# A change to a kernel

A Trainium2 kernel in raw Bass for eight cores. Each change is traced through the code before it is run; then its result is given, and at the end why.

## The inputs

The reference program's inputs, by name, type and shape, before any split over the cores:

~~~text
x: float32 [8, 256, 128]
ctx_1024: float32 [8, 256, 128]
g_xattn: float32 [4]
g_ffn: float32 [4]
L0_xattn_igate_kernel: float32 [384, 4]
L0_xattn_igate_bias: float32 [4]
L0_xattn_fgate_kernel: float32 [384, 4]
L0_xattn_fgate_bias: float32 [4]
L0_xattn_rms_scale: float32 [32]
L0_ffn_router_w: float32 [128, 8]
L0_ffn_w1: float32 [8, 128, 512]
L0_ffn_b1: float32 [8, 512]
L0_ffn_w2: float32 [8, 512, 128]
L0_ffn_b2: float32 [8, 128]
L0_ffn_gamma: float32 [8, 128]
L0_ffn_beta: float32 [8, 128]
L1_xattn_Wq: float32 [128, 128]
L1_xattn_Wk: float32 [128, 128]
L1_xattn_Wv: float32 [128, 128]
L1_ffn_router_w: float32 [32, 128]
L1_ffn_router_bias: float32 [32]
L1_ffn_gate_w: float32 [32, 128, 128]
L1_ffn_up_w: float32 [32, 128, 128]
L1_ffn_down_w: float32 [32, 128, 128]
L1_ffn_sgate_w: float32 [512, 128]
L1_ffn_sup_w: float32 [512, 128]
L1_ffn_sdown_w: float32 [128, 512]
L2_xattn_Wq: float32 [128, 128]
L2_xattn_Wkv: float32 [16, 128]
L2_xattn_Wc: float32 [128, 128]
L2_ffn_q_w: float32 [128, 128]
L2_ffn_q_b: float32 [128]
L2_ffn_k_w: float32 [128, 64]
L2_ffn_k_b: float32 [64]
L2_ffn_v_w: float32 [128, 64]
L2_ffn_v_b: float32 [64]
L2_ffn_o_w: float32 [128, 128]
L2_ffn_o_b: float32 [128]
L2_ffn_router_w: float32 [128, 8]
L2_ffn_router_b: float32 [8]
L2_ffn_w1: float32 [8, 128, 256]
L2_ffn_b1: float32 [8, 256]
L2_ffn_w2: float32 [8, 256, 128]
L2_ffn_b2: float32 [8, 128]
L3_xattn_Wq: float32 [128, 128]
L3_xattn_bq: float32 [128]
L3_xattn_Wk: float32 [128, 128]
L3_xattn_bk: float32 [128]
L3_xattn_Wv: float32 [128, 128]
L3_xattn_bv: float32 [128]
L3_ffn_gate_w: float32 [8, 128]
L3_ffn_lb_bias: float32 [8]
L3_ffn_w1: float32 [8, 128, 128]
L3_ffn_w2: float32 [8, 128, 128]
L3_ffn_cfc: float32 [128, 128]
L3_ffn_cproj: float32 [128, 128]
~~~

## The kernel

This version passes the check below. Parts that the changes do not touch are left out, as marked.

~~~python
from contextlib import ExitStack
import numpy as np
import concourse.bass as bass
from concourse import mybir
F32 = mybir.dt.float32
F16 = mybir.dt.float16
BF16 = mybir.dt.bfloat16
U32 = mybir.dt.uint32
ALU = mybir.AluOpType
ACT = mybir.ActivationFunctionType
X_AXIS = mybir.AxisListType.X
CORES = 8
P = 128
N, D = 256, 128
T = N // P
NHEAD = 16
BLK = 32
HG = P // BLK
GROUPS = NHEAD // HG
NEG = -1e30
BIG = 3e38
LN_EPS = 1e-5
SHIFT = 1024.0
G_SCALE = 1024.0
W_SCALE = 64.0
WARM = (0, 9, 10, 9, 8, 2, 9, 13)
WARM_TURNED = (0, 3, 2, 3, 2, 2, 2, 3)
WARM_OUT = (4, 1)
WARM_UP = 8
PIECE = 1024
RING = 4
class Steps:
    def __init__(self, sem):
        self.sem, self.n = sem, 0
    def inc(self, ins):
        ins.then_inc(self.sem, 1)
        self.n += 1
    def link(self, eng, ins):
        ins.then_inc(self.sem, 1)
        self.n += 1
        eng.wait_ge(self.sem, self.n)
class Ctx:
    pass
def ln_vector(nc, k, dve, i, prep=()):
    st = k.dve_steps
    for t in range(T):
        ins = nc.vector.bn_stats(k.stats[:, t, :], k.x[:, t, :])
        st.inc(ins)
    dve.wait_ge(st.sem, st.n)
    for t in range(T):
        ins = nc.vector.bn_aggr(k.mv[:, t, :], k.stats[:, t, :])
# ... lines 52 to 60 left out
def ln_std(nc, k, act, i):
    act.wait_ge(k.ln_var, i + 1)
    nc.scalar.activation(k.std[:, :], k.mv[:, :, 1], ACT.Sqrt, bias=k.ln_eps[:, 0:1]).then_inc(k.ln_std, 1)
def warm_up(nc, k, products, bank=5):
    for _ in range(products):
        nc.tensor.matmul(k.ps[:, bank, :], k.shift_zeros[:, 0:P], k.shift_zeros[:, :], start=True, stop=True)
def ln_tensor(nc, k, pe, i, prep=(), after=None):
    for p in prep:
        p.tensor(pe)
    if after is not None:
        pe.wait_ge(after, 8)
    if WARM[i]:
        warm_up(nc, k, WARM[i])
    for t in range(T):
        pe.wait_ge(k.ln_xn, T * i + t + 1)
        nc.tensor.transpose(k.ps[:, 7, t * P:(t + 1) * P], k.xn[:, t, :], k.ident).then_inc(k.ln_tp, 1)
    if WARM_TURNED[i]:
        warm_up(nc, k, WARM_TURNED[i])
def ln_scalar(nc, k, act, i, prep=()):
    for p in prep:
        p.scalar(act)
    if i:
        ln_std(nc, k, act, i)
    act.wait_ge(k.ln_tp, T * (i + 1))
    nc.scalar.activation(k.xnT[:, :], k.ps[:, 7, 0:N], ACT.Copy).then_inc(k.ln_T, 1)
class Loads:
    def __init__(self, nc, k):
        self.k = k
        self.s = {n: k.sem("in_" + n) for n in ("x", "early", "ctx", "first", "first_rows", "consts", "l0f_aux", "l0f_dn", "l1x", "l1f_dn", "gating", "l2x",
                                                "l2m", "l3x", "l2f_dn", "l3f_dn")}
        self.s_piece = [k.sem(f"in_piece{i}") for i in range(RING)]
        self.s_hi, self.s_lo = k.sem("piece_hi"), k.sem("piece_lo")
        self.pieces = []
        for tag in ("l0f", "l1f", "l2f", "l3f"):
            cols = k.d[tag + "_up"].shape[1]
            for a in range(0, cols, PIECE):
                self.pieces.append((tag, a, min(PIECE, cols - a), k.up_at[tag] + a))
        self.first = {tag: [p[0] for p in self.pieces].index(tag) for tag in ("l0f", "l1f", "l2f", "l3f")}
    def whole(self, nc, sp, name, dst, src):
        sp.dma_start(dst[:, :], src).then_inc(self.s[name], 16)
    def piece(self, nc, sp, p):
        tag, a, n, _ = self.pieces[p]
        if p >= RING:
            sp.wait_ge(self.s_lo, p - RING + 1)
        sp.dma_start(self.k.ring[:, p % RING, 0:n], self.k.d[tag + "_up"][:, a:a + n]).then_inc(self.s_piece[p % RING], 16)
    def make_hi(self, nc, act, p, part=0, parts=1):
        _, _, n, at = self.pieces[p]
        if part == 0:
            act.wait_ge(self.s_piece[p % RING], 16 * (p // RING + 1))
        a, b = n * part // parts, n * (part + 1) // parts
        piece = self.k.ring[:, p % RING, a:b]
        nc.scalar.activation(self.k.w_hi[:, at + a:at + b], piece, ACT.Copy, scale=W_SCALE)
        ins = nc.scalar.activation(piece, piece, ACT.Copy, scale=W_SCALE)
        if part == parts - 1:
            ins.then_inc(self.s_hi, 1)
    def make_lo(self, nc, pool, p, parts=1):
        _, _, n, at = self.pieces[p]
        pool.wait_ge(self.s_hi, p + 1)
        for part in range(parts):
            a, b = n * part // parts, n * (part + 1) // parts
            ins = nc.gpsimd.tensor_tensor(self.k.w_lo[:, at + a:at + b], self.k.ring[:, p % RING, a:b], self.k.w_hi[:, at + a:at + b],
                                          ALU.subtract)
        ins.then_inc(self.s_lo, 1)
    def need(self, pe, tag, col):
        pe.wait_ge(self.s_lo, self.first[tag] + col // PIECE + 1)
# ... lines 126 to 153 left out
def mlstm(nc, k, prep):
    NH, HD = 4, 32
    W3 = N + P
    SCALE = float(1.0 / np.sqrt(HD))
# ... lines 158 to 175 left out
    L = k.loads
# ... lines 177 to 179 left out
    def tensor(pe):
# ... lines 181 to 192 left out
        pe.wait_ge(k.ln_T, 1)
        nc.tensor.matmul(gates, wg[:, 0, :], k.xnT[:, :], start=False, stop=True).then_inc(s_g, 1)
        def scores(r):
            hs = slice(HD * r, HD * (r + 1))
            st = k.ps[:, r, :]
            nc.tensor.matmul(st[:, 0:N], k.ctxT[hs, 0:P], k.xnT[hs, :], start=True, stop=True)
            nc.tensor.matmul(st[:, N:W3], k.ctxT[hs, P:N], k.xnT[hs, P:N], start=True, stop=True).then_inc(s_st, 1)
        def mask(r):
            nc.tensor.matmul(lg_bank(r)[:, 0:W3], k.identb[:, :], k.cmask[:, :], start=True, stop=False, skip_group_check=True)
        def log_decay(r):
            lg = lg_bank(r)
            sel = k.head_row[0:NH, r * P:(r + 1) * P]
            nc.tensor.matmul(lg[:, 0:N], sel, ntop, start=False, stop=False, skip_group_check=True)
            nc.tensor.matmul(lg[:, N:W3], sel, ntop[:, P:N], start=False, stop=True, skip_group_check=True).then_inc(s_lg, 1)
        def weigh(r):
            pe.wait_ge(s_c, r + 1)
            c = cT[r % 2]
            nc.tensor.matmul(out[:, 0, r, :], c[:, 0:P], Vm[:, 0, r, :], start=True, stop=True)
            nc.tensor.matmul(out[:, 1, r, :], c[:, P:N], Vm[:, 0, r, :], start=True, stop=False)
            nc.tensor.matmul(out[:, 1, r, :], c[:, N:W3], Vm[:, 1, r, :], start=False, stop=True).then_inc(s_o, 1)
        def turn(i, src):
            for t in range(T):
                at = NH * (2 * i + t)
                ins = nc.tensor.transpose(cols_psum[:, at:at + NH], src[:, t * P:(t + 1) * P], k.ident[0:NH, 0:NH])
            ins.then_inc(s_tp, 1)
# ... lines 218 to 239 left out
    def scalar(act):
        st = k.act_steps
        nc.scalar.preload_act_table_set("sqrt_and_others")
        act.wait_ge(k.s_eps, 1)
        ln_std(nc, k, act, 0)
        act.wait_ge(s_ctp, 1)
        nc.scalar.activation(k.ctxT[:, :], k.ps[:, 5, 0:N], ACT.Copy).then_inc(s_ctx, 1)
        ln_scalar(nc, k, act, 0)
        nc.scalar.preload_act_table_set("natural_log_exp_and_others")
        act.wait_ge(s_abs, 1)
        st.link(act, nc.scalar.activation(e1, e1, ACT.Exp))
        nc.scalar.activation(soft, e1, ACT.Ln, bias=1.0).then_inc(s_soft, 1)
        nc.scalar.preload_act_table_set("exp_and_others")
        nc.scalar.activation(k.tanh_g[:, :], k.g_all, ACT.Tanh).then_inc(k.s_tanh, 1)
        act.wait_ge(s_top, 1)
        nc.scalar.activation(em, m_, ACT.Exp, scale=-1.0).then_inc(s_em, 1)
        act.wait_ge(s_cols, 1)
        for r in range(NH):
            act.wait_ge(s_lg, r + 1)
            if r >= 2:
                act.wait_ge(s_c, r - 1)
            lg = lg_bank(r)
            nc.scalar.activation(dT[r % 2][:, 0:N], lg[:, 0:N], ACT.Exp, bias=aT[:, 0, r:r + 1])
            nc.scalar.activation(dT[r % 2][:, N:W3], lg[:, N:W3], ACT.Exp, bias=aT[:, 1, r:r + 1]).then_inc(s_d, 1)
            if r:
                L.make_hi(nc, act, r - 1)
        L.make_hi(nc, act, NH - 1)
        nc.scalar.preload_act_table_set("sqrt_and_others")
        act.wait_ge(L.s["consts"], 16)
        prep.scalar(act)
    def pool(pool):
        pool.wait_ge(L.s["ctx"], 16)
        nc.gpsimd.tensor_copy(Vm[:, :, :, 0:HD], k.ctx[:, :, :].rearrange("p t (h e) -> p t h e", h=NH)).then_inc(s_v, 1)
        for p in range(2):
            L.make_lo(nc, pool, p)
        pool.wait_ge(s_ss, 1)
        nc.gpsimd.tensor_tensor(ss, ss, k.mhalf[:, 0:T * NH], ALU.pow).then_inc(s_rs, 1)
# ... lines 277 to 328 left out
class Feed:
    def __init__(self, nc, k, tag, ln, E, K, kind, router, bias=None, guard=None):
        self.nc, self.k, self.tag, self.ln, self.E, self.K, self.kind = nc, k, tag, ln, E, K, kind
        self.router, self.bias, self.guard = router, bias, guard
        self.s_xh, self.s_xl, self.s_logits, self.s_arg, self.s_exp, self.s_G = k.feed_sems
        self.at = ("l0f", "l1f", "l2f", "l3f").index(tag) + 1
        E, K = self.E, self.K
        cut = lambda at, n: k.misc[:, at:at + T * n].rearrange("p (t e) -> p t e", t=T)
        self.pick, self.left = cut(0, E + 8), cut(96, E + 8)
        self.raw, self.ex, self.mask, self.pm = [cut(192 + 64 * i, E) for i in range(4)]
        self.top, self.one = cut(448, 8), k.misc[:, 464:464 + T]
        self.logits = k.ps[:, 7, N:N + T * E].rearrange("p (t e) -> p t e", t=T)
    def inputs_scalar(self, act, prep=()):
        nc, k = self.nc, self.k
        for p in prep:
            p.scalar(act)
        ln_std(nc, k, act, self.ln)
        act.wait_ge(k.ln_tp, T * (self.ln + 1))
        nc.scalar.activation(k.xh[:, :], k.ps[:, 7, 0:N], ACT.Copy).then_inc(self.s_xh, 1)
        nc.scalar.activation(k.xnT[:, :], k.ps[:, 7, 0:N], ACT.Copy).then_inc(k.ln_T, 1)
        nc.scalar.preload_act_table_set("exp_and_others")
    def inputs_vector(self, dve):
        dve.wait_ge(self.k.ln_T, self.ln + 1)
        self.nc.vector.tensor_tensor(self.k.xl[:, :], self.k.xnT[:, :], self.k.xh[:, :], ALU.subtract).then_inc(self.s_xl, 1)
    def logits_tensor(self, pe, ready, count):
        nc, k = self.nc, self.k
        pe.wait_ge(ready, count)
        for t in range(T):
            ins = nc.tensor.matmul(self.logits[:, t, :], k.xnT[:, t * P:(t + 1) * P], self.router, start=True, stop=True)
        ins.then_inc(self.s_logits, 1)
    def exp_scalar(self, act):
        act.wait_ge(self.s_arg, self.at)
        if self.kind == "sigmoid":
            self.nc.scalar.activation(self.ex, self.raw, ACT.Exp, scale=-1.0).then_inc(self.s_exp, 1)
        else:
            self.nc.scalar.activation(self.ex, self.ex, ACT.Exp).then_inc(self.s_exp, 1)
    def pads_vector(self, dve):
        self.nc.vector.memset(self.pick[:, :, self.E:], BIG)
    def pick_vector(self, dve):
        nc, st, E, K = self.nc, self.k.dve_steps, self.E, self.K
# ... lines 369 to 385 left out
        st.link(dve, nc.vector.tensor_tensor(self.mask, logits, self.left[:, :, 0:E], ALU.not_equal))
    def weigh_vector(self, dve, midway=None, scale=1.0):
        nc, k, st, E = self.nc, self.k, self.k.dve_steps, self.E
        one, ex, pm = self.one, self.ex, self.pm
# ... lines 390 to 406 left out
        st.link(dve, nc.vector.reciprocal(one, one))
        nc.vector.scalar_tensor_tensor(k.G[:, :, 0:E], pm, scale, by_token, ALU.mult, ALU.mult).then_inc(self.s_G, 1)
        dve.wait_ge(self.s_G, self.at)
    def up(self, pe, out, col):
        nc, k = self.nc, self.k
        at = k.up_at[self.tag] + col
        for n, (w, x) in enumerate(((k.w_hi, k.xh), (k.w_lo, k.xh), (k.w_hi, k.xl))):
            ins = nc.tensor.matmul(out, w[:, at:at + P], x[:, :], start=(n == 0), stop=(n == 2))
        return ins
def normed_experts(nc, k, ln, prep=()):
# ... lines 417 to 420 left out
    H = [k.P32[:, i, :].rearrange("p (f n) -> p f n", f=NF) for i in range(R)]
# ... lines 422 to 431 left out
    bank = lambda e, b: k.ps[:, b, 0:N]
# ... lines 433 to 439 left out
        def downs(e):
            pe.wait_ge(s_act, NF * (e + 1))
            if e == 0:
                pe.wait_ge(L.s["l0f_dn"], 16)
            if e >= R:
                pe.wait_ge(s_R, e - R + 1)
            for t in range(T):
                for b in range(NF):
                    w2 = k.dn[tag][:, (e * NF + b) * P:(e * NF + b + 1) * P]
                    ins = nc.tensor.matmul(down(e)[:, t, :], H[e % R][:, b, t * P:(t + 1) * P], w2, start=(b == 0), stop=(b == NF - 1))
            ins.then_inc(s_dn, 1)
# ... lines 451 to 469 left out
    def scalar(act):
        f.inputs_scalar(act, prep)
        f.exp_scalar(act)
        for e in range(E):
            if e >= R:
                act.wait_ge(s_dn, e - R + 1)
            for b in range(NF):
                i = e * NF + b
                act.wait_ge(s_up, i + 1)
                nc.scalar.activation(H[e % R][:, b, :], k.ps[:, b, 0:N], ACT.Gelu, bias=b1[:, i:i + 1],
                                     scale=1.0 / W_SCALE).then_inc(s_act, 1)
                if i % 2:
                    L.make_hi(nc, act, 4 + i // 8, i // 2 % 4, 4)
            if e == 2:
                act.wait_ge(s_gtp, 1)
                nc.scalar.activation(gT, k.ps[0:E, 6, 0:N], ACT.Copy).then_inc(s_gT, 1)
        nc.scalar.preload_act_table_set("sqrt_and_others")
    def pool(pool):
        pool.wait_ge(L.s["l0f_aux"], 16)
        pool.wait_ge(k.ln_xn, T * (ln + 1))
        def residual(e):
            if e >= 2:
                pool.wait_ge(s_R, e - 1)
            nc.gpsimd.tensor_tensor(xb[e % 2], k.xn[:, :, :], b2[:, e * D:(e + 1) * D].unsqueeze(1).to_broadcast([P, T, D]),
                                    ALU.add).then_inc(s_xb, 1)
# ... lines 495 to 526 left out
        def weighted(e):
            dve.wait_ge(s_rs, e + 1)
            st.link(dve, nc.vector.tensor_tensor(fw[e % 2], frs[e % 2], k.G[:, :, e:e + 1].rearrange("p t e -> p (t e)"), ALU.mult))
            for t in range(T):
                if e == 0:
                    ins = nc.vector.tensor_scalar(acc[:, t, :], Z[0][:, t, :], fw[0][:, t:t + 1], None, ALU.mult)
                else:
                    ins = nc.vector.scalar_tensor_tensor(acc[:, t, :], Z[e % 2][:, t, :], fw[e % 2][:, t:t + 1], acc[:, t, :],
                                                         ALU.mult, ALU.add)
            st.link(dve, ins)
# ... lines 537 to 546 left out
class Gated:
    LAGS = {"swiglu": (5, 4, 4), "gelu": (3, 2, 1), "relu2": (4, 4, 4)}
# ... lines 549 to 566 left out
    def cols(self, u):
        return N * (2 if self.kind == "gelu" else len(self.units[u]))
    def gated_before(self, u):
        return sum(1 for v in range(u) if v not in self.shared)
    def banks(self, u):
        es = self.units[u]
        if self.kind == "swiglu":
            return [(2 * (u % 2), [2 * e for e in es]), (2 * (u % 2) + 1, [2 * e + 1 for e in es])]
        return [(u % 4, [2 * es[0], 2 * es[0] + 1] if self.kind == "gelu" else es)]
    def downs(self, u):
        es = self.units[u]
        return [(2 * es[0] + i, i) for i in range(2)] if self.kind == "gelu" else [(e, i) for i, e in enumerate(es)]
    def steps(self):
        return range(len(self.units) + self.LAG)
# ... lines 581 to 628 left out
    def shared_experts(self):
        return [e for u in self.shared for e in self.units[u]]
# ... lines 631 to 639 left out
        for bank, blocks in banks:
# ... lines 641 to 643 left out
    def turn_gates(self, pe):
        nc, k = self.nc, self.k
        pe.wait_ge(self.s_parts, self.at)
        for t in range(T):
            ins = nc.tensor.transpose(self.GTp[:, t * P:(t + 1) * P], k.G2[:, t, :], k.identh)
        if self.b2 is not None:
            for t in range(T):
                ins = nc.tensor.transpose(k.ps[0:8, 5, t * P:(t + 1) * P], k.G[:, t, 0:8], k.ident)
        ins.then_inc(self.s_Gtp, 1)
    def scalar(self, act):
        nc, k, f, U = self.nc, self.k, self.f, len(self.units)
        f.exp_scalar(act)
        per = len(self.banks(0))
        for s in self.steps():
            if s < U:
                bank, n = self.banks(s)[0][0], self.cols(s)
                act.wait_ge(self.s_up, per * s + 1)
                if self.kind == "gelu":
                    if s >= self.RAW:
                        act.wait_ge(self.s_h, s - self.RAW + 1)
                    for i in range(2):
                        b = self.units[s][0] * 2 + i
                        nc.scalar.activation(self.raw[s % self.RAW][:, i * N:(i + 1) * N], k.ps[:, bank, i * N:(i + 1) * N],
                                             ACT.Gelu, bias=self.b1[:, b:b + 1], scale=1.0 / W_SCALE).then_inc(self.s_act, 1)
                else:
                    if s >= 2:
                        act.wait_ge(self.s_raw, s - 1)
                    nc.scalar.activation(self.sg[s % 2][:, 0:n], k.ps[:, bank, 0:n],
                                         ACT.Silu if self.kind == "swiglu" else ACT.Relu, scale=1.0 / W_SCALE).then_inc(self.s_act, 1)
            if s == self.turn[1]:
                act.wait_ge(self.s_Gtp, self.at)
                ins = nc.scalar.activation(k.GT2[0:64, :], self.GTp, ACT.Copy)
                if self.b2 is not None:
                    ins = nc.scalar.activation(k.GTf[0:8, :], k.ps[0:8, 5, 0:N], ACT.Copy, scale=1.0 / G_SCALE)
                ins.then_inc(self.s_GT, 1)
            for p in [p for at, p in self.make if at == s]:
                k.loads.make_hi(nc, act, p)
        if self.done is None:
            nc.scalar.preload_act_table_set("sqrt_and_others")
    def pool(self, pool):
        for _, p in self.make:
            self.k.loads.make_lo(self.nc, pool, p)
    def hidden(self, dve, u):
        nc, k, n = self.nc, self.k, self.cols(u)
        dve.wait_ge(self.s_act, u + 1)
        dve.wait_ge(self.s_up, len(self.banks(0)) * (u + 1))
        if u >= self.RAW and u - self.RAW in self.shared:
            dve.wait_ge(self.s_dn, u - self.RAW + 1)
        nc.vector.scalar_tensor_tensor(self.raw[u % self.RAW][:, 0:n], k.ps[:, self.banks(u)[-1][0], 0:n],
                                       1.0 / W_SCALE if u in self.shared else 1.0 / W_SCALE / G_SCALE,
                                       self.sg[u % 2][:, 0:n], ALU.mult, ALU.mult).then_inc(self.s_raw, 1)
# ... lines 695 to 712 left out
    def split_gates(self, dve):
        nc, k, st, E = self.nc, self.k, self.k.dve_steps, self.f.E
        G, hi, lo = k.G[:, :, 0:E], k.G2[:, :, 0:E], k.G2[:, :, 32:32 + E]
        st.link(dve, nc.vector.tensor_copy(hi, G))
        nc.vector.tensor_tensor(lo, G, hi, ALU.subtract).then_inc(self.s_parts, 1)
    def vector(self, dve):
        nc, k, f, st, U = self.nc, self.k, self.f, self.k.dve_steps, len(self.units)
# ... lines 720 to 730 left out
        for s in self.steps():
# ... lines 732 to 734 left out
            if 0 <= u < U and u not in self.shared:
                self.gate(dve, u)
        dve.wait_ge(self.s_dn, U + (self.b2 is not None))
        for t in range(T):
            y, x, tanh = self.y[:, t, :], k.x[:, t, :], k.tanh_g[:, self.gi:self.gi + 1]
# ... lines 740 to 749 left out
    def tensor(pe):
        ln_tensor(nc, k, pe, ln, prep)
        g.tensor(pe)
    def scalar(act):
        g.f.inputs_scalar(act, prep)
        g.scalar(act)
    def pool(pool):
        g.pool(pool)
    def vector(dve):
        ln_vector(nc, k, dve, ln, prep)
        g.f.pads_vector(dve)
        g.f.inputs_vector(dve)
        g.vector(dve)
    return dict(tensor=tensor, scalar=scalar, gpsimd=pool, vector=vector)
def values_psum(k, a, bank, t):
    return k.ps[:, bank, t * P:t * P + NHEAD * a.dv].rearrange("p (h e) -> p h e", e=a.dv)
def values_copy(nc, k, a, bank):
    for t in range(T):
        ins = nc.scalar.activation(a.V[:, t, :, 0:a.dv], values_psum(k, a, bank, t), ACT.Copy)
    return ins
class ContextKeys:
    def __init__(self, nc, k, a, part, bank):
        self.nc, self.k, self.a, self.part, self.bank = nc, k, a, part, bank
        self.s_p, self.s_hi, self.s_packed = a.key_sems[:3]
        self.groups = [(g, k.ps[:, bank, c:c + N]) for g, c in ((2 * part, 0), (2 * part + 1, N))] if part < 2 else None
# ... lines 775 to 787 left out
    def scalar(self, act):
        nc, k, a = self.nc, self.k, self.a
        act.wait_ge(self.s_p, self.part + 1)
        if self.groups:
            if a.bias is not None:
                act.wait_ge(a.s_sb, 1)
            if self.part:
                act.wait_ge(self.s_packed, 1)
            for g, kk in self.groups:
                hi = k.hi[:, 4 + g % 2, :]
                if a.bias is None:
                    ins = nc.scalar.activation(hi, kk, ACT.Identity, bias=k.shift_rows)
                else:
                    ins = nc.scalar.activation(hi, kk, ACT.Identity, bias=a.signed[:, 4 + g:5 + g], scale=a.sign_k)
        else:
            ins = values_copy(nc, k, a, self.bank)
        ins.then_inc(self.s_hi, 1)
    def vector(self, dve):
        nc, k, a = self.nc, self.k, self.a
        if not self.groups:
            return
        dve.wait_ge(self.s_hi, self.part + 1)
        if a.after is not None:
            dve.wait_ge(a.after.s_place, a.PLACED)
# ... lines 812 to 818 left out
class ContextChoice:
    def __init__(self, nc, k, a, biased, banks):
        self.nc, self.k, self.a, self.biased, self.banks = nc, k, a, biased, banks
        self.s_p, self.s_hi = k.sem("choice_projected"), k.sem("choice_hi")
        self.kv = k.ps[:, banks[1], 0:T * 16].rearrange("p (t e) -> p t e", t=T)
    def tensor(self, pe):
        nc, k, a = self.nc, self.k, self.a
        pe.wait_ge(k.loads.s[a.in_sem], 16)
        for t in range(T):
            nc.tensor.matmul(self.kv[:, t, :], k.ctxT[:, t * P:(t + 1) * P], a.w["kv"], start=True, stop=True)
        nc.tensor.matmul(k.ps[:, self.banks[0], 0:N], a.w["full"], k.ctxT[:, :], start=True, stop=True).then_inc(self.s_p, 1)
    def spread(self, part):
        return self.k.Kc[:, :, :].rearrange("p t (j r) -> p t j r", j=HG)[:, :, :, 2 + 8 * part:10 + 8 * part]
    def keys(self):
        return self.kv[:, :, 0:8].unsqueeze(2).to_broadcast([P, T, HG, 8])
    def scalar(self, act):
        nc, k = self.nc, self.k
        act.wait_ge(k.s_fill, 3)
        act.wait_ge(self.s_p, 1)
        for part in (0, 2):
            nc.scalar.activation(self.spread(part), self.keys(), ACT.Copy)
        nc.scalar.activation(k.Vc[:, :, 0, :], self.kv[:, :, 8:16], ACT.Copy).then_inc(self.s_hi, 1)
        nc.scalar.activation(k.choice[:, :], k.ps[:, self.banks[0], 0:N], ACT.Copy).then_inc(self.s_hi, 1)
    def vector(self, dve):
        nc, k = self.nc, self.k
        dve.wait_ge(self.s_hi, 1)
        nc.vector.tensor_tensor(self.spread(1), self.keys(), self.spread(0), ALU.subtract)
        nc.vector.tensor_tensor(k.Vc[:, :, 1, :], self.kv[:, :, 8:16], k.Vc[:, :, 0, :], ALU.subtract)
        for a in self.biased:
            dve.wait_ge(k.loads.s[a.in_sem], 16)
            nc.vector.tensor_scalar(a.signed[:, 0:4], a.bias[:, 0:4], a.sign_q, None, ALU.mult)
            nc.vector.tensor_scalar(a.signed[:, 4:8], a.bias[:, 4:8], a.sign_k, k.shift_rows, ALU.mult, ALU.add).then_inc(a.s_sb, 1)
class Attention:
    DMA_PLACES = (1, 2)
    PLACED = 16 * NHEAD
    UNITS = 2 * GROUPS
    def __init__(self, nc, k, n, tag, ln, kd, dv, scale, w, K, V, in_sem, keys, bias=None, bias_v=None, done=None):
        self.done, self.after = done, None
        self.nc, self.k, self.n, self.tag, self.ln, self.kd, self.dv, self.scale = nc, k, n, tag, ln, kd, dv, scale
        self.w, self.K, self.V, self.in_sem, self.keys, self.bias, self.bias_v = w, K, V, in_sem, keys, bias, bias_v
        self.own, self.mqa = keys == "own", keys == "chosen"
        self.sign_q, self.sign_k = [k.signs[:, c:c + 1] for c in ((0, 1) if kd == 8 else (2, 3))]
        (self.s_pj, self.s_hi, self.s_prep, self.s_mx, self.s_rd, self.s_nm, self.s_mt, self.s_qa, self.s_st, self.s_ex,
         self.s_pv, self.s_ot, self.s_otp) = k.attention_sems
        self.b_pj = self.b_hi = self.b_prep = self.b_nm = self.b_mt = self.b_qa = self.b_pv = self.b_ot = GROUPS * n
        self.b_mx = self.b_rd = NHEAD * n
        self.b_st = self.b_ex = self.UNITS * n
        if bias is not None:
            self.s_sb, self.signed = k.sem(f"{tag}_signed_bias"), k.signed[:, 8 * (n % 2):8 * (n % 2) + 8]
        if keys == "ctx":
            self.key_sems = [k.sem(f"{tag}_keys_{n}") for n in ("projected", "hi", "packed", "placed")]
            self.s_place = self.key_sems[3]
            self.s_places = [self.s_place] * GROUPS
        if self.own:
            self.s_places = {g: k.sem(f"{tag}_keys_placed{g}") for g in self.DMA_PLACES}
            self.s_v, self.s_vc = [k.sem(f"{tag}_values{x}") for x in ("", "_copied")]
        if self.mqa:
            self.select_sems()
        self.OT = [k.ps[:, 6 + g % 2, 0:N] for g in range(GROUPS)]
        self.OS = [k.PL_f32[:, g * N:(g + 1) * N] for g in range(GROUPS)]
        self.O = k.ps[:, 2:4, :].rearrange("p t (h e) -> p t h e", h=NHEAD)
        self.MT = [k.ps[:, b, N:N + P].bitcast(F16) for b in (6, 6, 7, 6)]
        self.mx = k.small[:, 0:16].rearrange("p (r t j) -> p r t j", r=2, t=T)
        self.rs = k.small[:, 16:16 + T * NHEAD].rearrange("p (t h) -> p t h", t=T)
        self.attn = k.attn[:, :, 0:NHEAD * dv].rearrange("p t (h e) -> p t h e", h=NHEAD)
    def head(self, j):
        return slice(BLK * j, BLK * (j + 1))
    def place_keys(self, nc, sp):
        k = self.k
        sp.wait_ge(k.s_fill, 3)
        for g in self.DMA_PLACES if self.own else range(GROUPS):
            if self.own:
                sp.wait_ge(self.s_prep, self.b_prep + g + 1)
            else:
                sp.wait_ge(self.key_sems[2], g // 2 + 1)
            for j in range(HG):
                sp.dma_start(k.KZ[self.head(j), g, j, :], self.K[self.head(j), g, :]).then_inc(self.s_places[g], 16)
    def group_keys(self, g):
        return 0 if self.mqa else g
    def q_psum(self, g):
        return self.k.ps[:, (7, 5, 4, 7)[g], 0:N]
    def k_psum(self, g):
        return self.k.ps[:, (7, 5, 4, 7)[g], N:2 * N]
    def proj(self, pe, g):
        nc, k = self.nc, self.k
        if g == 3:
            pe.wait_ge(self.s_prep, self.b_prep + 1)
            if self.own:
                pe.wait_ge(self.s_vc, 1)
        ins = nc.tensor.matmul(self.q_psum(g), self.w["q"][:, g * P:(g + 1) * P], k.xnT[:, :], start=True, stop=True)
        if self.own:
            ins = nc.tensor.matmul(self.k_psum(g), self.w["k"][:, g * P:(g + 1) * P], k.xnT[:, :], start=True, stop=True)
        ins.then_inc(self.s_pj, 1)
    def own_values(self, pe):
        nc, k, nv = self.nc, self.k, NHEAD * self.dv
        pe.wait_ge(self.s_prep, self.b_prep + 1)
        for t in range(T):
            out = k.ps[:, 7, t * P:t * P + nv]
            nc.tensor.matmul(out, k.xnT[:, t * P:(t + 1) * P], self.w["v"][:, 0:nv], start=True, stop=False)
            ins = nc.tensor.matmul(out, k.ones[0:1, :], self.bias_v[0:1, 0:nv], start=False, stop=True)
        ins.then_inc(self.s_v, 1)
    def max_scores(self, pe, g, js):
        nc, k = self.nc, self.k
        pe.wait_ge(self.s_prep, self.b_prep + g + 1)
        if self.keys == "ctx" and g == 0 and js[0] == 0:
            pe.wait_ge(self.s_place, self.PLACED)
        if self.own and g in self.DMA_PLACES and js[0] == 0:
            pe.wait_ge(self.s_places[g], 16 * HG)
        for j in js:
            if 4 * g + j >= 2:
                pe.wait_ge(self.s_rd, self.b_rd + 4 * g + j - 1)
            for t in range(T):
                ins = nc.tensor.matmul(k.ps[:, j % 2, t * N:(t + 1) * N], k.Qs[:, g, t * P:(t + 1) * P],
                                       k.KZ[:, self.group_keys(g), j, :], start=True, stop=True)
            ins.then_inc(self.s_mx, 1)
    def turn(self, pe, g):
        nc, k = self.nc, self.k
        pe.wait_ge(self.s_nm, self.b_nm + g + 1)
        if g:
            pe.wait_ge(self.s_qa, self.b_qa + g)
        if g == 3:
            pe.wait_ge(self.s_ot, self.b_ot + 1)
        for t in range(T):
            ins = nc.tensor.transpose(self.MT[g][:, t * P:(t + 1) * P], k.NM[:, g % 2, t, :], k.identh)
        ins.then_inc(self.s_mt, 1)
    def scores_T(self, pe, u):
# ... lines 945 to 947 left out
        if g:
            pe.wait_ge(self.s_ex, self.b_ex + u - 1)
        elif hc == 1:
            pe.wait_ge(self.s_prep, self.b_prep + 3)
        for jj in range(2):
            keys = k.KZ[:, self.group_keys(g), 2 * hc + jj, :]
            for t in range(T):
                ins = nc.tensor.matmul(k.ps[:, 2 + 2 * hc + jj, t * N:(t + 1) * N], keys[:, t * P:(t + 1) * P],
                                       k.Qaug[:, g % 2, :], start=True, stop=True)
        ins.then_inc(self.s_st, 1)
    def weigh(self, pe, g):
        nc, k = self.nc, self.k
        pe.wait_ge(self.s_ex, self.b_ex + 2 * g + 2)
        if g >= 2:
            pe.wait_ge(self.s_ot, self.b_ot + g - 1)
        at = 2 * (g % 2)
        probs = k.P32[:, at:at + 2, :].rearrange("p u (j s q) -> p (u j) s q", j=2, s=T)
        for s in range(T):
            for j in range(HG):
                ins = nc.tensor.matmul(self.OT[g][self.head(j), :], self.V[:, s, 0 if self.mqa else HG * g + j, :], probs[:, j, s, :],
                                       start=(s == 0), stop=(s == T - 1))
        ins.then_inc(self.s_pv, 1)
    def turn_out(self, pe, g):
        nc, k = self.nc, self.k
        pe.wait_ge(self.s_ot, self.b_ot + g + 1)
        for t in range(T):
            ins = nc.tensor.transpose(k.ps[:, 2 + t, g * P:(g + 1) * P], self.OS[g][:, t * P:(t + 1) * P], k.ident)
        if g == GROUPS - 1:
            ins.then_inc(self.s_otp, 1)
    def tensor(self, pe):
        nc, k = self.nc, self.k
        pe.wait_ge(self.k.loads.s[self.in_sem], 16)
        pe.wait_ge(self.k.loads.s["gating"], 16)
        pe.wait_ge(self.k.ln_T, self.ln + 1)
        if self.own:
            pe.wait_ge(self.k.s_fill, 4)
        if self.mqa:
            self.score_context(pe)
        for g in range(2 if self.keys == "ctx" else 3):
            self.proj(pe, g)
        if self.mqa:
            self.choose(pe)
        self.max_scores(pe, 0, (0, 1))
        if self.keys == "ctx":
            self.proj(pe, 2)
        self.max_scores(pe, 0, (2, 3))
        if self.own:
            self.own_values(pe)
        else:
            self.proj(pe, 3)
            self.max_scores(pe, 1, (0, 1))
        for u in range(self.UNITS):
            g, hc = u // 2, u % 2
            if hc == 0:
                self.turn(pe, g)
                if (1 if self.own else 0) < g < GROUPS - 1:
                    self.max_scores(pe, g + 1, (2,))
            self.scores_T(pe, u)
            if self.own and u < 4:
                if u == 1:
                    self.max_scores(pe, 1, range(HG))
                    self.proj(pe, 3)
                if u == 2:
                    self.max_scores(pe, 2, (0, 1))
                if u == 3:
                    self.max_scores(pe, 2, (2, 3))
                    self.weigh(pe, 0)
                    self.max_scores(pe, 3, (0, 1))
                continue
            if hc == 0 and g + 1 < GROUPS:
                self.max_scores(pe, g + 1, (3,) if g else (2, 3))
            if hc == 1 and g >= 1:
                self.weigh(pe, g - 1)
            if hc == 1 and g + 2 < GROUPS:
                self.max_scores(pe, g + 2, (0, 1))
        pe.wait_ge(self.s_ex, self.b_ex + self.UNITS - 1)
        for g in range(GROUPS - 1):
            self.turn_out(pe, g)
        self.weigh(pe, GROUPS - 1)
        self.turn_out(pe, GROUPS - 1)
    def proj_hi(self, act, g):
        nc, k = self.nc, self.k
        act.wait_ge(self.s_pj, self.b_pj + g + 1)
        if self.bias is not None and g == 0:
            act.wait_ge(self.s_sb, 1)
        if self.bias is None:
            ins = nc.scalar.activation(k.hi[:, g, :], self.q_psum(g), ACT.Copy)
        else:
            ins = nc.scalar.activation(k.hi[:, g, :], self.q_psum(g), ACT.Identity, bias=self.signed[:, g:g + 1], scale=self.sign_q)
        if self.own:
            if g >= 2:
                act.wait_ge(self.s_prep, self.b_prep + g - 1)
            ins = nc.scalar.activation(k.hi[:, 4 + g % 2, :], self.k_psum(g), ACT.Identity, bias=self.signed[:, 4 + g:5 + g], scale=self.sign_k)
        ins.then_inc(self.s_hi, 1)
    def scalar(self, act):
        nc, k = self.nc, self.k
        for g in range(2 if self.keys == "ctx" else 3):
            self.proj_hi(act, g)
        nc.scalar.preload_act_table_set("exp_and_others")
        if self.mqa:
            self.choice_scalar(act)
        if self.own:
            act.wait_ge(self.s_v, 1)
            values_copy(nc, k, self, 7).then_inc(self.s_vc, 1)
        for g in range(2 if self.keys == "ctx" else 3, GROUPS):
            if not (self.own and g == 3):
                self.proj_hi(act, g)
        for u in range(self.UNITS):
            act.wait_ge(self.s_st, self.b_st + u + 1)
            if u >= 4:
                act.wait_ge(self.s_pv, self.b_pv + u // 2 - 1)
            hc = u % 2
            s = k.ps[:, 2 + 2 * hc:4 + 2 * hc, :].rearrange("p a b -> p (a b)")
            nc.scalar.activation(k.P32[:, u % 4, :], s, ACT.Exp, scale=self.scale).then_inc(self.s_ex, 1)
            if self.own and u == 1:
                self.proj_hi(act, 3)
            if u in (3, 5):
                self.copy_out(act, u // 2 - 1)
        self.copy_out(act, 2)
        self.copy_out(act, 3)
        nc.scalar.preload_act_table_set("sqrt_and_others")
    def copy_out(self, act, g):
        act.wait_ge(self.s_pv, self.b_pv + g + 1)
        self.nc.scalar.activation(self.OS[g], self.OT[g], ACT.Copy).then_inc(self.s_ot, 1)
    def pack(self, dve, g):
        nc, k = self.nc, self.k
        dve.wait_ge(self.s_hi, self.b_hi + g + 1)
        if self.bias is None:
            ins = nc.vector.scalar_tensor_tensor(k.Qs[:, g, :], k.hi[:, g, :], self.sign_q, self.q_psum(g), ALU.mult, ALU.add)
        else:
            ins = nc.vector.scalar_tensor_tensor(k.Qs[:, g, :], self.q_psum(g), self.bias[:, g:g + 1], k.hi[:, g, :], ALU.add, ALU.add)
        if self.own:
            ins = nc.vector.scalar_tensor_tensor(self.K[:, g, :], self.k_psum(g), self.bias[:, 4 + g:5 + g],
                                                 k.hi[:, 4 + g % 2, :], ALU.add, ALU.add)
            if g not in self.DMA_PLACES:
                k.dve_steps.link(dve, ins)
            for j in range(0 if g in self.DMA_PLACES else HG):
                ins = nc.vector.tensor_copy(k.KZ[self.head(j), g, j, :], self.K[self.head(j), g, :])
        if self.mqa and g == 0:
            for j in range(2, HG):
                ins = nc.vector.tensor_copy(k.KZ[self.head(j), 0, j, :], self.chosen_keys[self.head(j), :])
        ins.then_inc(self.s_prep, 1)
    def maxima(self, dve, g, js):
        nc, k = self.nc, self.k
        for j in js:
            dve.wait_ge(self.s_mx, self.b_mx + 4 * g + j + 1)
            nc.vector.tensor_reduce(self.mx[:, g % 2, :, j], k.ps[:, j % 2, :].rearrange("p (t n) -> p t n", t=T), X_AXIS,
                                    ALU.max).then_inc(self.s_rd, 1)
    def shifts(self, dve, g):
        nc, k, st = self.nc, self.k, self.k.dve_steps
        dve.wait_ge(self.s_rd, self.b_rd + 4 * g + 4)
        if g >= 2:
            dve.wait_ge(self.s_mt, self.b_mt + g - 1)
        nm = k.NM[:, g % 2, :, :].rearrange("p t (j r) -> p t j r", r=BLK)
        full = k.small[:, 56:64].rearrange("p (t j) -> p t j", t=T)
        for out in (full, nm[:, :, :, 0]):
            ins = nc.vector.tensor_scalar(out, self.mx[:, g % 2, :, :], -1.0 / SHIFT, None, ALU.mult)
        st.link(dve, ins)
        nc.vector.tensor_tensor(nm[:, :, :, 1], full, nm[:, :, :, 0], ALU.subtract).then_inc(self.s_nm, 1)
    def shift_q(self, dve, g):
        nc, k = self.nc, self.k
        dve.wait_ge(self.s_mt, self.b_mt + g + 1)
        if g >= 2:
            dve.wait_ge(self.s_st, self.b_st + 2 * g - 2)
        nc.vector.tensor_tensor(k.Qaug[:, g % 2, :], self.MT[g], k.Qs[:, g, :], ALU.add).then_inc(self.s_qa, 1)
    def vector(self, dve):
        nc, k, st, dv = self.nc, self.k, self.k.dve_steps, self.dv
        if self.mqa:
            self.choice_vector(dve)
        self.pack(dve, 0)
        if self.own:
            self.maxima(dve, 0, (0, 1))
        self.pack(dve, 1)
        self.maxima(dve, 0, range(2 if self.own else 0, HG))
        for g in range(GROUPS):
            self.shifts(dve, g)
            if g == 0:
                self.pack(dve, 2)
            elif g + 1 < GROUPS and not (g == 1 and self.own):
                self.maxima(dve, g + 1, (0,))
            self.shift_q(dve, g)
            if g == 0:
                if not self.own:
                    self.pack(dve, 3)
                self.maxima(dve, 1, range(HG))
            elif g == 1 and self.own:
                self.pack(dve, 3)
                self.maxima(dve, 2, range(HG))
            elif g + 1 < GROUPS:
                self.maxima(dve, g + 1, range(1, HG))
        dve.wait_ge(self.s_otp, self.n + 1)
        st.link(dve, nc.vector.reciprocal(self.rs, self.O[:, :, :, dv]))
        ins = nc.vector.tensor_tensor(self.attn, self.O[:, :, :, 0:dv], self.rs.unsqueeze(3).to_broadcast([P, T, NHEAD, dv]), ALU.mult)
        if self.done is not None:
            ins.then_inc(self.done, 1)
        else:
            st.link(dve, ins)
    def select_sems(self):
        k, tag = self.k, self.tag
        self.s_score, self.s_oh, self.s_ohtp, self.s_ohT, self.s_sel, self.s_chosen = [
            k.sem(f"{tag}_{x}") for x in ("context_scores", "onehot", "onehot_tp", "onehot_T", "selected", "chosen")]
        as_f16 = lambda u: k.P32[:, u, 0:N].bitcast(F16)
        self.oh = as_f16(0).rearrange("p (t m) -> p t m", t=T)
        self.ohT = as_f16(1).rearrange("p (m q) -> p m q", m=T)
        self.chosen_keys = k.ps[:, 1, 0:N]
        self.ohTp = k.ps[:, 6, 0:N].bitcast(F16)
    def score_context(self, pe):
        nc, k = self.nc, self.k
        for t in range(T):
            nc.tensor.matmul(k.ps[:, 2 + t, 0:N], k.xnT[:, t * P:(t + 1) * P], k.choice[:, :], start=True, stop=True).then_inc(self.s_score, 1)
    def choose(self, pe):
        nc, k = self.nc, self.k
        pe.wait_ge(self.s_oh, 1)
        for m in range(T):
            for t in range(T):
                ins = nc.tensor.transpose(self.ohTp[:, m * N + t * P:m * N + (t + 1) * P], self.oh[:, t, m * P:(m + 1) * P], k.identh)
        ins.then_inc(self.s_ohtp, 1)
        pe.wait_ge(self.s_ohT, 1)
# ... lines 1166 to 1175 left out
    def choice_scalar(self, act):
        nc, k = self.nc, self.k
        act.wait_ge(self.s_ohtp, 1)
        nc.scalar.activation(k.P32[:, 1, 0:N].bitcast(F16), self.ohTp, ACT.Copy).then_inc(self.s_ohT, 1)
        act.wait_ge(self.s_sel, 1)
        for j in range(2):
            nc.scalar.activation(k.KZ[self.head(j), 0, j, :], self.chosen_keys[self.head(j), :], ACT.Copy)
        act.wait_ge(self.s_sel, 2)
        nc.scalar.activation(self.V[:, :, 0, 0:8], k.ps[:, 0, 0:T * 8].rearrange("p (t e) -> p t e", t=T),
                             ACT.Copy).then_inc(self.s_chosen, 1)
    def choice_vector(self, dve):
        nc, k, st = self.nc, self.k, self.k.dve_steps
# ... lines 1188 to 1203 left out
    def tensor(pe):
        ln_tensor(nc, k, pe, a.ln, prep, after)
        a.tensor(pe)
    def scalar(act):
        ln_scalar(nc, k, act, a.ln, prep)
        a.scalar(act)
    def pool(pool):
        if pieces:
            pool.wait_ge(a.s_nm, a.b_nm + 1)
        for p in pieces:
            k.loads.make_lo(nc, pool, p, 4)
    def vector(dve):
        ln_vector(nc, k, dve, a.ln, prep)
        a.vector(dve)
        k.dve_steps.link(dve, nc.vector.scalar_tensor_tensor(k.x[:, :, :], k.attn[:, :, :], k.tanh_g[:, add:add + 1], k.x[:, :, :],
                                                             ALU.mult, ALU.add))
    return dict(tensor=tensor, scalar=scalar, gpsimd=pool, vector=vector)
def projected_attention_stage(nc, k, a, add, w_out, later, prep=()):
# ... lines 1222 to 1236 left out
    def scalar(act):
        ln_scalar(nc, k, act, a.ln, prep)
        a.scalar(act)
        act.wait_ge(s_tp, 1)
        nc.scalar.activation(k.attnT[:, :], k.ps[:, 0, 0:N], ACT.Copy).then_inc(s_T, 1)
    def pool(pool):
        nc.gpsimd.memset(later.V[:, :, :, later.dv:later.dv + 1], 1.0)
        nc.gpsimd.memset(later.V[:, :, :, later.dv + 1:BLK], 0.0).then_inc(k.s_fill, 1)
    def vector(dve):
        ln_vector(nc, k, dve, a.ln, prep)
        a.vector(dve)
        dve.wait_ge(s_o, 1)
        k.dve_steps.link(dve, nc.vector.scalar_tensor_tensor(k.x[:, :, :], k.ps[:, 1, 0:N].rearrange("p (t d) -> p t d", t=T),
                                                             k.tanh_g[:, add:add + 1], k.x[:, :, :], ALU.mult, ALU.add))
    return dict(tensor=tensor, scalar=scalar, gpsimd=pool, vector=vector)
class Latent:
    def __init__(self, nc, k, a, w_out, b_out):
        self.nc, self.k, self.a, self.w_out, self.b_out = nc, k, a, w_out, b_out
        self.s_at = a.done
        self.s_tp, self.s_T, self.s_o, self.s_out = [k.sem(f"{a.tag}_{n}") for n in ("attn_tp", "attn_T", "projected", "tokens_T")]
        self.rows = NHEAD * a.dv
def latent_stage(nc, k, lat, g, prep=()):
    a, rows = lat.a, lat.rows
    def tensor(pe):
        ln_tensor(nc, k, pe, a.ln, prep)
        a.tensor(pe)
        warm_up(nc, k, WARM_OUT[0])
        pe.wait_ge(lat.s_at, 1)
        for t in range(T):
            ins = nc.tensor.transpose(k.ps[0:rows, 0, t * P:(t + 1) * P], k.attn[:, t, 0:rows], k.ident)
        ins.then_inc(lat.s_tp, 1)
        warm_up(nc, k, WARM_OUT[1])
        pe.wait_ge(lat.s_T, 1)
        nc.tensor.matmul(k.ps[:, 1, 0:N], lat.w_out[0:rows, :], k.attnT[0:rows, :], start=True, stop=True).then_inc(lat.s_o, 1)
        g.tensor(pe)
    def scalar(act):
        ln_scalar(nc, k, act, a.ln, prep)
        a.scalar(act)
        act.wait_ge(lat.s_tp, 1)
        nc.scalar.activation(k.attnT[0:rows, :], k.ps[0:rows, 0, 0:N], ACT.Copy).then_inc(lat.s_T, 1)
        act.wait_ge(lat.s_o, 1)
        nc.scalar.activation(k.xh[:, :], k.ps[:, 1, 0:N], ACT.Identity, bias=lat.b_out).then_inc(g.f.s_xh, 1)
        nc.scalar.activation(k.xnT[:, :], k.ps[:, 1, 0:N], ACT.Identity, bias=lat.b_out).then_inc(lat.s_out, 1)
        g.scalar(act)
    def pool(pool):
        g.pool(pool)
    def vector(dve):
        ln_vector(nc, k, dve, a.ln, prep)
        a.vector(dve)
        g.f.pads_vector(dve)
        dve.wait_ge(lat.s_out, 1)
        nc.vector.tensor_tensor(k.xl[:, :], k.xnT[:, :], k.xh[:, :], ALU.subtract).then_inc(g.f.s_xl, 1)
        g.vector(dve)
    return dict(tensor=tensor, scalar=scalar, gpsimd=pool, vector=vector)
EARLY = dict(ident=P, gates=8, gate_w=3 * 36, gate_b=2)
FIRST = dict(rms=D, mask=N + P)
FIRST_ROWS = dict(head_row=4 * P)
CONSTS = dict(signs=4, shift=1, iota=N)
# ... lines 1295 to 1299 left out
def views(buf, spec):
    out, at = {}, 0
    for name, width in spec.items():
        out[name] = buf[:, at:at + width]
        at += width
    return out
def program(nc, d, out):
    with ExitStack() as ctx:
        k = Ctx()
        k.d = d
        def sb(name, shape, dt=F32):
            return ctx.enter_context(nc.sbuf_tensor(name, shape, dt))
        k.sem = lambda name: ctx.enter_context(nc.semaphore(name))
        k.x, k.xn, k.ctx, k.attn = [sb(n, [P, T, D]) for n in ("x", "xn", "ctx", "attn")]
        k.xnT, k.ctxT, k.attnT = [sb(n, [P, N]) for n in ("xnT", "ctxT", "attnT")]
# ... lines 1315 to 1318 left out
        k.Qs, k.hi = sb("Qs", [P, GROUPS, N], F16), sb("hi", [P, GROUPS + 2, N], F16)
# ... lines 1320 to 1326 left out
        k.one_hot, k.identh = k.gating[:, 0:32 * P], k.gating[:, 32 * P:33 * P]
# ... lines 1328 to 1359 left out
        k.ps = ctx.enter_context(nc.psum_tensor("ps", [P, 8, 512], F32))
# ... lines 1361 to 1396 left out
            def _(sp):
                k.loads.sync(nc, sp, att)
                for t in range(T):
                    sp.wait_ge(k.s_done, t + 1)
                    sp.dma_start(out[t * P:(t + 1) * P, :], k.x[:, t, :]).then_inc(k.s_stored, 16)
                sp.wait_ge(k.s_stored, 16 * T)
            @block.tensor
            def _(pe):
                for stage in stages:
                    stage["tensor"](pe)
            @block.scalar
            def _(act):
                for stage in stages:
                    stage["scalar"](act)
            @block.vector
            def _(dve):
                for stage in stages:
                    stage["vector"](dve)
# ... lines 1415 to 1432 left out
def joined(spec, parts):
    a = np.zeros((P, sum(spec.values())), np.float32)
    at = 0
    for name, width in spec.items():
        part = parts[name]
        a[0:part.shape[0], at:at + width] = part
        at += width
    return a
def layouts(i):
# ... lines 1442 to 1445 left out
    def blocks(a, kd):
        a = f(a).reshape(a.shape[0], -1, kd)
        z = np.zeros(a.shape[:2] + (BLK,), np.float32)
        for r in range(3):
            z[:, :, 2 + r * kd:2 + (r + 1) * kd] = a
        return z.reshape(a.shape[0], -1)
    def bias_cols(q, kk, kd):
        return np.concatenate([blocks(np.asarray(v).reshape(1, -1), kd).reshape(-1, P).T for v in (q, kk)], 1)
# ... lines 1454 to 1468 left out
    o["first"] = joined(FIRST, dict(
        rms=np.repeat(np.tile(f(i["L0_xattn_rms_scale"]), 4).reshape(1, D), P, 0),
# ... lines 1471 to 1499 left out
        bias=bias_cols(half(i["L2_ffn_q_b"]), i["L2_ffn_k_b"], 4), bias_v=f(i["L2_ffn_v_b"]).reshape(1, -1), out=f(i["L2_ffn_o_w"]),
# ... lines 1501 to 1504 left out
        bias=bias_cols(i["L3_xattn_bq"], i["L3_xattn_bk"], 8), bias_v=f(i["L3_xattn_bv"]).reshape(1, -1),
        router=f(i["L3_ffn_gate_w"]).T, router_b=spread(i["L3_ffn_lb_bias"])))
    return o
def kernel(**inputs):
# ... lines 1509 to 1514 left out
    for name, a in {**shared, **{n: a[0] for n, a in tokens.items()}}.items():
        d[name] = nc.dram_tensor(f"in_{name}", a.shape, mybir.dt.from_np(a.dtype), kind="ExternalInput").ap()
    out = nc.dram_tensor("out_x", (N, D), F32, kind="ExternalOutput").ap()
# ... lines 1518 to 1523 left out
~~~

## The check

Each version is built for the chip and then run in the instruction-level simulator with its race detector on. The run must end, and the outputs must be finite and agree with the reference within bounds. A version can fail by a data race, a semaphore race, a deadlock, NaN or inf, wrong values, a read of memory that it has not written, or a refusal by the build. The simulator fills memory that was never written with NaN and refuses most reads of bytes that still belong to an earlier tile. The race detector takes semaphore waits and drains, with what follows from them, as order. Queue order serves between TensorE's matmuls and transposes, except in the row-tile case below; on another engine it does not order a compute instruction's write after an earlier compute instruction's read, whatever the distance. It also counts as data races, when nothing orders them, two engines on one PSUM bank and 32-partition quadrant, reads included; two matmuls from different row tiles of one tiling mode into one bank and quadrant; and two Pool instructions in which different Q7 cores both read or both write the same 16 partitions, the cores being counted from each operand's start partition. A wait on an engine's compute instruction covers its earlier compute instructions. Most reads of SBUF or PSUM bytes last written under another tensor's name are refused, padding included.

## Change 1, to the kernel above

~~~diff
--- before.py
+++ after.py
@@ -858,6 +858,8 @@
         self.w, self.K, self.V, self.in_sem, self.keys, self.bias, self.bias_v = w, K, V, in_sem, keys, bias, bias_v
         self.own, self.mqa = keys == "own", keys == "chosen"
         self.sign_q, self.sign_k = [k.signs[:, c:c + 1] for c in ((0, 1) if kd == 8 else (2, 3))]
+        self.summed = (3,) if keys != 'own' else ()
+        self.s_sum = k.sem(f"{tag}_hi_summed_{n}")
         (self.s_pj, self.s_hi, self.s_prep, self.s_mx, self.s_rd, self.s_nm, self.s_mt, self.s_qa, self.s_st, self.s_ex,
          self.s_pv, self.s_ot, self.s_otp) = k.attention_sems
         self.b_pj = self.b_hi = self.b_prep = self.b_nm = self.b_mt = self.b_qa = self.b_pv = self.b_ot = GROUPS * n
@@ -905,10 +907,19 @@
             pe.wait_ge(self.s_prep, self.b_prep + 1)
             if self.own:
                 pe.wait_ge(self.s_vc, 1)
-        ins = nc.tensor.matmul(self.q_psum(g), self.w["q"][:, g * P:(g + 1) * P], k.xnT[:, :], start=True, stop=True)
+        ins = nc.tensor.matmul(self.q_psum(g), self.w["q"][:, g * P:(g + 1) * P], k.xnT[:, :], start=True,
+                               stop=g not in self.summed, skip_group_check=True)
         if self.own:
-            ins = nc.tensor.matmul(self.k_psum(g), self.w["k"][:, g * P:(g + 1) * P], k.xnT[:, :], start=True, stop=True)
+            ins = nc.tensor.matmul(self.k_psum(g), self.w["k"][:, g * P:(g + 1) * P], k.xnT[:, :], start=True,
+                                   stop=g not in self.summed, skip_group_check=True)
         ins.then_inc(self.s_pj, 1)
+    def add_hi(self, pe, g):
+        nc, k = self.nc, self.k
+        pe.wait_ge(self.s_hi, self.b_hi + g + 1)
+        ins = nc.tensor.matmul(self.q_psum(g), k.identh, k.hi[:, g, :], start=False, stop=True, skip_group_check=True)
+        if self.own:
+            ins = nc.tensor.matmul(self.k_psum(g), k.identh, k.hi[:, 4 + g % 2, :], start=False, stop=True, skip_group_check=True)
+        ins.then_inc(self.s_sum, 1)
     def own_values(self, pe):
         nc, k, nv = self.nc, self.k, NHEAD * self.dv
         pe.wait_ge(self.s_prep, self.b_prep + 1)
@@ -991,11 +1002,13 @@
         if self.keys == "ctx":
             self.proj(pe, 2)
         self.max_scores(pe, 0, (2, 3))
+        self.add_hi(pe, 2)
         if self.own:
             self.own_values(pe)
         else:
             self.proj(pe, 3)
             self.max_scores(pe, 1, (0, 1))
+            self.add_hi(pe, 3)
         for u in range(self.UNITS):
             g, hc = u // 2, u % 2
             if hc == 0:
@@ -1030,7 +1043,9 @@
         act.wait_ge(self.s_pj, self.b_pj + g + 1)
         if self.bias is not None and g == 0:
             act.wait_ge(self.s_sb, 1)
-        if self.bias is None:
+        if self.bias is None and g in self.summed:
+            ins = nc.scalar.activation(k.hi[:, g, :], self.q_psum(g), ACT.Identity, scale=self.sign_q)
+        elif self.bias is None:
             ins = nc.scalar.activation(k.hi[:, g, :], self.q_psum(g), ACT.Copy)
         else:
             ins = nc.scalar.activation(k.hi[:, g, :], self.q_psum(g), ACT.Identity, bias=self.signed[:, g:g + 1], scale=self.sign_q)
@@ -1039,6 +1054,18 @@
                 act.wait_ge(self.s_prep, self.b_prep + g - 1)
             ins = nc.scalar.activation(k.hi[:, 4 + g % 2, :], self.k_psum(g), ACT.Identity, bias=self.signed[:, 4 + g:5 + g], scale=self.sign_k)
         ins.then_inc(self.s_hi, 1)
+    def pack_summed(self, act, g):
+        nc, k = self.nc, self.k
+        act.wait_ge(self.s_sum, self.summed.index(g) + 1)
+        if g == 2:
+            act.wait_ge(self.s_prep, self.b_prep + 2)
+        if self.bias is None:
+            ins = nc.scalar.activation(k.Qs[:, g, :], self.q_psum(g), ACT.Copy)
+        else:
+            ins = nc.scalar.activation(k.Qs[:, g, :], self.q_psum(g), ACT.Identity, bias=self.bias[:, g:g + 1])
+        if self.own:
+            ins = nc.scalar.activation(self.K[:, g, :], self.k_psum(g), ACT.Identity, bias=self.bias[:, 4 + g:5 + g])
+        ins.then_inc(self.s_prep, 1)
     def scalar(self, act):
         nc, k = self.nc, self.k
         for g in range(2 if self.keys == "ctx" else 3):
@@ -1052,6 +1079,8 @@
         for g in range(2 if self.keys == "ctx" else 3, GROUPS):
             if not (self.own and g == 3):
                 self.proj_hi(act, g)
+        for g in self.summed:
+            self.pack_summed(act, g)
         for u in range(self.UNITS):
             act.wait_ge(self.s_st, self.b_st + u + 1)
             if u >= 4:
@@ -1121,14 +1150,10 @@
         self.maxima(dve, 0, range(2 if self.own else 0, HG))
         for g in range(GROUPS):
             self.shifts(dve, g)
-            if g == 0:
-                self.pack(dve, 2)
-            elif g + 1 < GROUPS and not (g == 1 and self.own):
+            if 0 < g < GROUPS - 1 and not (g == 1 and self.own):
                 self.maxima(dve, g + 1, (0,))
             self.shift_q(dve, g)
             if g == 0:
-                if not self.own:
-                    self.pack(dve, 3)
                 self.maxima(dve, 1, range(HG))
             elif g == 1 and self.own:
                 self.pack(dve, 3)
~~~

### Trace

1. Hunks in order.
 - `Attention.__init__`: `self.summed = (3,)` unless `keys == 'own'`, then `()`; new semaphore `s_sum`, one per attention.
 - `proj`: `stop=g not in self.summed` and `skip_group_check=True` on banks (7, 5, 4, 7)[g].
 - New `add_hi`: PE waits `s_hi`, adds identh times `k.hi[:, g, :]` into `q_psum(g)` (and `k_psum(g)` when own), increments `s_sum`.
 - `tensor`: `add_hi(pe, 2)` for every kind, `add_hi(pe, 3)` for non-own kinds.
 - `proj_hi`: for a summed group without bias, Identity with `scale=self.sign_q`.
 - New `pack_summed` on ACT: waits `s_sum`, writes `k.Qs[:, g, :]` (and `self.K` when own), increments `s_prep`.
 - `scalar`: `for g in self.summed: self.pack_summed(act, g)` before the score loop.
 - `vector`: `pack(dve, 2)` is gone for all kinds, `pack(dve, 3)` is gone for non-own kinds.

2. Operands first. `k.identh` already serves as the transpose operand for `k.NM`, and `k.hi` is F16 [P, GROUPS + 2, N]. The matmul `k.identh` by `k.hi[:, g, :]` gives [P, N] = 256 fp32 columns inside one bank. TensorE reads SBUF and writes PSUM, which is legal. ACT reads PSUM and writes the SBUF tensor `Qs`, also legal. `s_sum` adds one semaphore per attention; the total cannot be formed because parts of `program` are left out. No SBUF or PSUM is added.

3. Does `start=False` after a finished group add or overwrite? The Trainium skill, under "PSUM — Partial Sum Buffer", says that a matmul without `first_mm` adds wherever the written bit is set, and that `last_mm` has no observable effect. `proj(pe, 2)` used `start=True` on bank 4, so the bits of columns 0:N are set. For context keys, the printed PE work between `proj(2)` and `add_hi(2)` is `max_scores(0, (2, 3))`, on banks `j % 2` = 0 and 1. Bank 4 is left alone, so the sum is formed.

4. Is `add_hi(2)` ordered after ACT's read of bank 4? Its wait is `self.s_hi, self.b_hi + g + 1` = b_hi + 3. With base 0, `proj_hi(0)`, `proj_hi(1)` and `proj_hi(2)` give 1, 2, 3. The third increment sits on the ACT instruction that reads `q_psum(2)` and writes `hi[:, 2]`. Both directions are closed by that wait. No DVE read of bank 4 remains, since `pack(dve, 2)` is gone. After `add_hi(2)`, `s_sum` is 1.

5. Context keys, group 3, values relative to the base. PE then issues `proj(pe, 3)`, which waits `s_prep` ≥ 1 from `pack(dve, 0)` and writes bank 7, columns 0:N, raising `s_pj` to 4. `max_scores(1, (0, 1))` waits `s_prep` ≥ 2 (`pack(dve, 1)`) and `s_rd` ≥ 3 and 4. DVE reaches these through `self.maxima(dve, 0, range(0, HG))`, since `s_mx` 1 to 4 are given by group 0. So PE does arrive at `add_hi(pe, 3)`.

6. ACT side. `proj_hi(act, 3)` waits `s_pj` ≥ 4, reads bank 7, writes `hi[:, 3]`, and sets `s_hi` to 4. The next ACT instruction belongs to `pack_summed(act, 3)`: `act.wait_ge(self.s_sum, self.summed.index(g) + 1)`. `(3,).index(3)` is 0, so the wait is for 1. Which increment meets it? `s_sum` became 1 at `add_hi(2)`, which PE issued before `proj(3)`. ACT has already waited on `proj(3)` through `s_pj` ≥ 4, and matmuls complete in program order. The wait is therefore already satisfied on arrival.

7. What does ACT do next? It reads `self.q_psum(3)`, bank 7 columns 0:N, into `k.Qs[:, 3, :]`. PE's `add_hi(3)` waits only for `s_hi` ≥ 4 and writes the same columns of bank 7 with `start=False`. Its completion would be `s_sum` = 2, for which nothing on ACT waits. The `if g == 2` wait does not apply. In the other direction, `s_hi` = 4 comes from `proj_hi(3)`, before the new read, so PE is not held until that read ends. Neither access is ordered against the other. They share the bank, all four quadrants and the bytes. Even apart from the bytes, the Trainium skill's PSUM page says two engines on one bank and quadrant at once collide.

8. Can an indirect path order them? Between `proj_hi(3)` and the read, ACT performs only the `s_sum` ≥ 1 wait. Between the `s_hi` wait and the write, PE performs nothing. No path exists, on any schedule.

9. Further along: who writes `k.Qs[:, 2, :]`? `pack(dve, 2)` is removed, and `pack_summed` runs only over `(3,)`. Nothing printed writes it. `s_prep` goes 1, 2 from DVE, then 3 from `pack_summed(3)`. At u = 1, `scores_T` waits `self.b_prep + 3`, which is met by group 3's increment. `max_scores(2, (0, 1))` also passes its wait for 3 and reads the unwritten group 2. Later, `max_scores(3, ...)` waits `b_prep + 4`, and only three increments exist in this attention, so PE stops there.

10. Own keys. `summed` is empty, so `s_prep` gets increments from `pack(0)`, `pack(1)` and, later, `pack(3)`. `scores_T` at u = 1 waits for 3. `pack(dve, 3)` waits `s_hi` ≥ 4 from `proj_hi(3)`, which needs `proj(3)`, issued by PE after that same `scores_T(1)`. This is a cycle, but loads and sections put it at a later layer (`l2m`). The stage list in `program` is left out.

11. Chosen keys: `proj_hi(3)` again follows `proj(3)`, and `add_hi(2)` increments `s_sum` first, so the off-by-one wait and the bank 7 conflict recur whichever non-own attention comes first. Parts of `choose` are left out and not needed.

12. Weighing. Three faults stand: the unordered ACT read and PE accumulation on bank 7; group 2 of `Qs` never packed; and `s_prep` short by one, which ends in a hang. The bank 7 race occurs before `max_scores(2, ...)` and before the wait for `b_prep + 4` in the same attention, and does not depend on timing. The forecast is a data race on bank 7 between `pack_summed(3)` and `add_hi(3)`, with the hang as the next likeliest report should the race be reported late.

Verdict before the run: it fails with a data race (chance of passing: 2 in 100).

### Result

The version failed with a data race.

~~~text
PsumBankConflict: PSUM bank conflict (core 0): PE WRITE(ps) and the earlier Activation READ(ps) both use PSUM bank 7, partitions 0-31, and nothing orders them: the earlier instruction is Activation instruction #109 and engine PE is only synchronized with Activation instructions through #108.
Prior Instruction I-2149 : ACT Activation wait:S[l1x_hi_summed_0]>=1 out=[dt.float16@Qs_set+768:[[1024, 128], [1, 256]]] in=[dt.float32@ps_set+3584:[[4096, 128], [1, 256]], 0, 1, 0] func=ActivationFunctionType.Copy  update:S[att_packed]++1
Current Instruction I-537 :  PE Matmult wait:S[att_proj_hi]>=4 out=[dt.float32@ps_set+3584:[[4096, 128], [1, 256]]] in=[dt.float16@hi_set+768:[[1536, 128], [1, 256]], dt.float16@gating_set+4096:[[4224, 128], [1, 128]]] start_tensor_calc=False stop_tensor_calc=True tile_size=(128, 128) tile_position=(0, 0)  update:S[l1x_hi_summed_0]++1
~~~

## Trying a fix

Steps 6 to 9 found it: ACT #109 reads bank 7 after l1x_hi_summed_0>=1, which add_hi(2) meets; add_hi(3), I-537, waits only for att_proj_hi>=4. `self.summed` omits group 2 everywhere; restoring it mends both counts. Own keys then also need k_psum's start bit off.

~~~diff
--- before.py
+++ after.py
@@ -859,5 +859,5 @@
         self.own, self.mqa = keys == "own", keys == "chosen"
         self.sign_q, self.sign_k = [k.signs[:, c:c + 1] for c in ((0, 1) if kd == 8 else (2, 3))]
-        self.summed = (3,) if keys != 'own' else ()
+        self.summed = (2, 3) if keys != 'own' else (2,)
         self.s_sum = k.sem(f"{tag}_hi_summed_{n}")
         (self.s_pj, self.s_hi, self.s_prep, self.s_mx, self.s_rd, self.s_nm, self.s_mt, self.s_qa, self.s_st, self.s_ex,
@@ -911,5 +911,5 @@
                                stop=g not in self.summed, skip_group_check=True)
         if self.own:
-            ins = nc.tensor.matmul(self.k_psum(g), self.w["k"][:, g * P:(g + 1) * P], k.xnT[:, :], start=True,
+            ins = nc.tensor.matmul(self.k_psum(g), self.w["k"][:, g * P:(g + 1) * P], k.xnT[:, :], start=g not in self.summed,
                                    stop=g not in self.summed, skip_group_check=True)
         ins.then_inc(self.s_pj, 1)
~~~

Group 3 now waits for s_sum 2, and group 2 is packed, so s_prep reaches 4 for every kind. For own keys, a second start=True in bank 4 would clear the q bits and make add_hi overwrite q; start=False lets k overwrite its cleared columns and keeps those bits. ACT's third s_prep increment follows DVE's two, and pack(3) follows through s_hi. Left-out lines of choose or scores_T are the main remaining risk. Chance of passing: 88 in 100.

The patched version passed the check.

The run confirms the repaired counts for every attention the program builds; the patched version was not run on a chip. The patch cures the fault and keeps the sums, extending them to group 2 of every kind, own keys included, with no wait added. It gives up nothing of the change. The `k_psum` start flag rests on the written-bit rule: no run tested that line alone, so its need is not proven by one. The printed lines show no other place to mend.

## Why change 1 failed

A count protects an access only if the wait cannot be met without the step that the access needs: with a threshold taken from a position in `self.summed`, no group outside that tuple may be able to raise `s_sum` before the wait is met. That follows from the code; the bank rule comes from the check and the Trainium skill's PSUM page. Before the change PE did not write group 3's bank again between its projection and DVE's pack, and `s_hi` ordered that pack after ACT's read.

A chip is harmed too (not run): overlap raises `PSUM_COLLISION`, and an early read packs group 3 without its `hi` term.

The trace in hindsight. Step 6 decided it, and steps 7 and 8 close the other paths. Step 10's layer `l2m` is a guess, since the stage list is left out; step 11 names parts of `choose` as left out. Step 12 ranks the hang as the next report, although by step 9 PE would read the unwritten group 2 before it reaches that wait. The result settles the conflict in attention `l1x`, whose kind of keys is not printed. It does not settle step 9 (`Qs` group 2 unwritten, `s_prep` one short) or step 10 (the own-keys cycle), neither of which was run to. The patched version has none of them: `pack_summed(act, 2)` writes group 2 and gives `s_prep` its third increment, for own keys before `scores_T` at u = 1 needs it. Step 3 follows the written bits for context keys, where bank 4 takes one projection; own keys put a second one there, which matters once group 2 is summed for them.

To carry over. When a wait's threshold comes from a position in a list of groups, check that no other group can increment the semaphore before the step that the wait is meant for; such an increment can satisfy the wait before the intended PSUM accumulation. An increment ordered after the wait, or after the increments that it counts, does no harm.
